# An RWKV time-mixing layer in 64-token chunks followed by a feed-forward block

A Trainium2 kernel in raw Bass, and a series of changes to it. Each change is traced through the code, then its result is given.

Each call of `attention` processes one chunk of 64 tokens for four batches, while the feed-forward work of the preceding chunk is interleaved through `ffn` calls; the first chunk runs with no feed-forward. The tensor engine (PE) writes PSUM banks that are handed out by the rings P, M, W, X and F. Each ring counts fills in a `*_full` semaphore and reads in one semaphore per kind of reader. The scalar engine (ACT) and the vector engine (DVE) empty the banks, the GpSimd engine (Pool) decays and updates the state S, and SP issues DMAs. Several SBUF buffers share bytes, such as KVM with D and KT with K1, so explicit waits order their uses.

## The inputs

The reference program's inputs, by name, type and shape:

~~~text
L0_attn_x: float32 [4, 2048, 512]
L0_attn_time_maa_x: float32 [1, 1, 512]
L0_attn_time_maa_w: float32 [1, 1, 512]
L0_attn_time_maa_k: float32 [1, 1, 512]
L0_attn_time_maa_v: float32 [1, 1, 512]
L0_attn_time_maa_r: float32 [1, 1, 512]
L0_attn_time_maa_g: float32 [1, 1, 512]
L0_attn_maa_w1: float32 [512, 160]
L0_attn_maa_w2: float32 [5, 32, 512]
L0_attn_time_decay: float32 [1, 1, 512]
L0_attn_td_w1: float32 [512, 64]
L0_attn_td_w2: float32 [64, 512]
L0_attn_u: float32 [16, 32]
L0_attn_Wr: float32 [512, 512]
L0_attn_Wk: float32 [512, 512]
L0_attn_Wv: float32 [512, 512]
L0_attn_Wg: float32 [512, 512]
L0_attn_Wo: float32 [512, 512]
L0_attn_ln_g: float32 [512]
L0_attn_ln_b: float32 [512]
L0_ffn_W_fc: float32 [2048, 512]
L0_ffn_ln_w: float32 [2048]
L0_ffn_ln_b: float32 [2048]
L0_ffn_W_proj: float32 [512, 2048]
~~~

## The kernel

This version passes the check below. Parts that the changes do not touch are left out, as marked.

~~~python
from contextlib import ExitStack
import numpy as np
import concourse.bass as bass
from concourse import mybir
F32 = mybir.dt.float32
F16 = mybir.dt.float16
U32 = mybir.dt.uint32
ALU = mybir.AluOpType
ACT = mybir.ActivationFunctionType
AX = mybir.AxisListType
B, T, C = 4, 2048, 512
HEADS, HD = 16, 32
HID = 2048
MIXR, DECR = 32, 64
CH = 64
COLS = B * CH
KC = C // 128
HPG = 128 // HD
MH = HID // 128
TILES = T // CH
PAIRS = B // 2
BLK = 32
GN_EPS = 1e-5 * 8 ** 2
LN_EPS = 1e-5
GAMMA_EPS = 1e-6
LEVELS = (2, 4, 8, 16)
MAA_X, MAA_W, MAA_K, MAA_V, MAA_R, MAA_G, DECAY, U, LN_G, LN_B = range(10)
NPAR = 10
MIX_PAR = (MAA_W, MAA_K, MAA_V, MAA_R, MAA_G)
W_R, W_K, W_V, W_G, W_O = range(5)
P_SEQ = [("td1", "act"), ("td20", "act"), ("td21", "act"), ("k0", "act"), ("k1", "act"), ("v0", "act"), ("v1", "act"),
         ("r0", "act"), ("r1", "act"), ("g0", "dve"), ("g1", "dve"), ("var", "act"), ("rb0", "dve"), ("rb1", "dve"),
         ("wo0", "dve"), ("wo1", "dve")]
M_SEQ = ([(f"{m}{g}", "dve") for m in ("mk", "mv", "mr", "mg") for g in range(2)]
         + [("w1a", "tanh"), ("w1b", "tanh"), ("mw0", "dve"), ("mw1", "dve")])
W_SEQ = [("l1_0", "dve"), ("l1_1", "dve"), ("l2", "dve"), ("l4", "dve"), ("l8", "dve"), ("l16", "dve"),
         ("l32_0", "act"), ("l32_1", "act"), ("xt0", "dve"), ("xt1", "dve")]
X_SEQ = [("kt0", "act"), ("kt1", "act"), ("kv0", "dve"), ("kv1", "dve"), ("kv2", "dve"), ("kv3", "dve")]
F_SEQ = [(f"{n}_{p}", e) for p in range(PAIRS)
         for n, e in (("fc0", "act"), ("fc1", "act"), ("fc2", "act"), ("fc3", "act"), ("pj", "product"), ("st", "stats"))]
RB_SEQ = {"l1_0": 0, "l1_1": 1, "l2": 0, "l4": 1, "l8": 0, "l16": 1, "l32": 0}
class Ring:
    def __init__(self, seq, depth, filled, emptied, before={}):
        self.names = [n for n, _ in seq]
        self.by = [e for _, e in seq]
        self.n, self.depth, self.filled, self.emptied = len(seq), depth, filled, emptied
        self.before = before
        assert self.n % depth == 0
    def bank(self, name):
        return self.names.index(name) % self.depth
    def full(self, it, name):
        return it * self.n + self.names.index(name) + 1 + self.before.get("filled", 0)
    def read(self, it, name):
        i = self.names.index(name)
        return it * self.by.count(self.by[i]) + self.by[:i + 1].count(self.by[i]) + self.before.get(self.by[i], 0)
    def wait_free(self, eng, it, name, first):
        i = self.names.index(name) - self.depth
        if i < 0 and first and "filled" not in self.before:
            return
        before = self.names[i % self.n]
        eng.wait_ge(self.emptied[self.by[i % self.n]], self.read(it if i >= 0 else it - 1, before))
class FeedForward:
    def __init__(self, alone, normalise=None, tokens=None, up=None, stats=None, down=None, bias=None, finish=None, normed=None, stored=None, late=None):
        self.alone, self.tokens, self.up, self.stats, self.down = alone, tokens, up, stats, down
        self.normalise, self.bias, self.finish, self.normed = normalise, bias, finish, normed
        self.late, self.stored = late, stored
def rwkv_ffn_kernel(nc, x_ch, x_tok, w_all, w1, w2a, w2b, td1, td2, par, wfc, wpj, ffn_wb, c_f32, c_mask, out,
                    tiles=TILES):
    with ExitStack() as ctx:
        def sb(name, shape, dt=F32):
            return ctx.enter_context(nc.sbuf_tensor(name, shape, dt))
        def sem(name):
            return ctx.enter_context(nc.semaphore(name))
        WALL = sb("WALL", [128, 5, KC, C])
# ... lines 75 to 79 left out
        PAR = sb("PAR", [128, KC, NPAR])
        WFC = sb("WFC", [128, KC, HID], F16)
        WPJ = sb("WPJ", [128, MH, C], F16)
        FWB = sb("FWB", [128, 2, MH])
        WSUM = sb("WSUM", [128, C])
        BSUM = sb("BSUM", [128, C])
        CF = sb("CF", [128, c_f32.shape[1]])
        CM = sb("CM", [128, c_mask.shape[1]], U32)
        o = 0
        IDENT = CF[:, o:o + 128]; o += 128
        BLKMASK = CF[:, o:o + 128]; o += 128
        ONES = CF[:, o:o + 128]; o += 128
        HEAD_MEAN = CF[:, o:o + HPG]; o += HPG
        MASK1 = CF[:, o:o + BLK]; o += BLK
        EPS = CF[:, o:o + 2]; o += 2
        ZERO = CF[:, o:o + 1]; o += 1
        MINUS_HALF = CF[:, o:o + 1]; o += 1
        ARENA1 = sb("ARENA1", [128, 8192])
        ARENA2 = sb("ARENA2", [128, 8192])
        RB = [ARENA1[:, 2048 * i:2048 * (i + 1)].rearrange("p (c h t) -> p c h t", c=KC, h=HPG) for i in range(2)]
        AB = ARENA1[:, 4096:6144].rearrange("p (h t) -> p h t", h=HEADS)
        A = ARENA1[:, 6144:7168]
        RSX = A.rearrange("p (q n) -> p q n", q=PAIRS)
        K1 = ARENA1[:, 7168:8192]
        KT = ARENA1[:, 7168:8192].rearrange("p (q n) -> p q n", q=PAIRS)
        S = ARENA2[:, 0:2048].rearrange("p (b c n) -> p b c n", b=B, c=KC)
        XF = [ARENA2[:, 2048 + 1024 * i:3072 + 1024 * i] for i in range(2)]
        YSB, YSQ = XF
        KM = ARENA2[:, 4096:5120]
        RM = ARENA2[:, 5120:6144]
        XTOK = KM.rearrange("p (h c) -> p h c", h=PAIRS)
        D = ARENA2[:, 6144:7168]
        G = ARENA2[:, 7168:8192]
        XT = sb("XT", [128, KC * B, CH + 1])
        XX = sb("XX", [128, KC * B, CH])
        TMA = sb("TMA", [128, COLS])
        TZTM = sb("TZTM", [DECR + MIXR, COLS])
        TZ, TMB = TZTM[0:DECR, :], TZTM[DECR:DECR + MIXR, :]
        TOT = {1: D}
        for n in (2, 4, 8, 16, 32, 64):
            TOT[n] = sb(f"TOT{n}", [128, KC * COLS // n])[:, :]
        V = sb("V", [128, PAIRS, C])
        KVM = D.rearrange("p (i n) -> p i n", i=2)
        RS = sb("RS", [128, PAIRS, KC, HPG])
        X1 = sb("X1", [128, PAIRS, C])
        BNS = sb("BNS", [128, PAIRS, 6])
        MV = sb("MV", [128, PAIRS, 2])
        RSTD = sb("RSTD", [128, PAIRS])
        XHI = sb("XHI", [128, PAIRS, KC, 128], F16)
        XLO = sb("XLO", [128, PAIRS, KC, 128], F16)
        GG = sb("GG", [128, 2, 2, 512])
        HHI = sb("HHI", [128, MH, 128], F16)
        HLO = sb("HLO", [128, MH, 128], F16)
        SUMS = sb("SUMS", [128, 2, 512])
        GR = sb("GR", [128, 2, 128])
        ST = sb("ST", [128, PAIRS, 4])
        FV, FSC = sb("FV", [128, PAIRS]), sb("FSC", [128, PAIRS])
        FBN = sb("FBN", [128, PAIRS, 6])
        FMV = sb("FMV", [128, PAIRS, 2])
        OSD = sb("OSD", [128, PAIRS])
        OUT = sb("OUT", [128, PAIRS, C])
        VHI, VLO = sb("VHI", [128, 2, MH], F16), sb("VLO", [128, 2, MH], F16)
        BELOW = [h[:, :, :].rearrange("p m t -> p (m t)") for h in (HHI, HLO)]
        PAUSE = sb("PAUSE", [1, 8])
        SC = sb("SC", [128, 32])
        AMAX = SC[:, 0:2]
        RED = GG[:, 0, 0, 0:256]
        VMEAN = GG[:, 1, 0, 0:KC * HEADS]
        psP = ctx.enter_context(nc.psum_tensor("psP", [128, 2, 512], F32))
        psW = ctx.enter_context(nc.psum_tensor("psW", [128, 2, 512], F32))
        psX = ctx.enter_context(nc.psum_tensor("psX", [128, 512], F32))
        psY = ctx.enter_context(nc.psum_tensor("psY", [128, 512], F32))
        psF = ctx.enter_context(nc.psum_tensor("psF", [128, 2, 512], F32))
# ... lines 153 to 180 left out
        P = Ring(P_SEQ, 2, p_full, {"act": p_act, "dve": p_dve})
        M = Ring(M_SEQ, 2, m_full, {"dve": m_dve, "tanh": tm_ready}, {"filled": 2, "dve": 2, "tanh": 2})
        M_BANKS = (psX, psY)
        W = Ring(W_SEQ, 2, w_full, {"act": w_act, "dve": w_dve})
        X = Ring(X_SEQ, 1, x_full, {"act": x_act, "dve": x_dve})
        F = Ring(F_SEQ, 2, f_full, {"act": f_act, "stats": f_stats, "product": f_product})
        xprev, xcur = XT[:, :, 0:CH], XT[:, :, 1:CH + 1]
        def cc(buf, c):
            return buf[:, c * COLS:(c + 1) * COLS]
        def halves(buf, n):
            v = buf.rearrange("p (q two n) -> p q two n", two=2, n=n)
            return v[:, :, 0, :], v[:, :, 1, :]
        def grow(v, n):
            return v.unsqueeze(2).broadcast_to([v.shape[0], v.shape[1], n])
        def rows(h):
            return slice(HD * h, HD * (h + 1))
        def level_queries(i, n, h):
            return (RB[i % 2][rows(h), :, h, :].rearrange("p c (q n) -> p c q n", n=n),
                    halves(RM[rows(h), :], n)[1].rearrange("p (c q) n -> p c q n", c=KC))
        NPL = len(LEVELS) + 2
        NWEIGHTS = 9
        POOL_PARTS = (2, 5, 7)
        def over_tiles(eng, attention, feed_forward):
            assert tiles > 2
            attention(0, True, None)
            attention(1, False, feed_forward(0, None))
            with eng.Fori(2, tiles) as it:
                attention(it, False, feed_forward(eng.snap(it - 1), eng.snap(it - 2)))
            feed_forward(tiles - 1, tiles - 2).alone()
# ... lines 210 to 237 left out
                def store(j, p):
                    sp.wait_ge(out_ready, PAIRS * j + p + 1)
                    sp.dma_start(out[j, :, p, :], OUT[:, p, :]).then_inc(out_stored, 16)
                def late():
                    if not first:
                        store(before, 1)
                def alone():
                    late()
                    store(j, 0)
                    store(j, 1)
# ... lines 248 to 251 left out
        def _(pe):
            pe.wait_ge(su_dve, 1)
            pe.wait_ge(const_in, 16 * 4)
            pe.matmul(psP[:, 0, 0:1], ONES, SC[:, 8:9], start=True, stop=True).then_inc(su_pe, 1)
            pe.wait_ge(su_dve, 2)
            pe.matmul(psP[:, 1, 0:1], ONES, SC[:, 9:10], start=True, stop=True).then_inc(su_pe, 1)
            pe.wait_ge(su_dve, 3)
            pe.transpose(psX[0:2, 0:128], SC[:, 10:12], IDENT).then_inc(su_pe, 1)
            pe.wait_ge(su_dve, 4)
            pe.matmul(psY[:, 0:1], ONES[0:2, :], SC[0:2, 14:15], start=True, stop=True)
            pe.matmul(psY[:, 1:2], ONES[0:2, :], SC[0:2, 15:16], start=True, stop=True).then_inc(su_pe, 1)
            def against_second(v):
                for m in range(MH):
                    for part, h in enumerate((VHI, VLO)):
                        mm = pe.matmul(psW[:, v, :], h[:, v, m:m + 1].broadcast_to([128, 128]), WPJ[:, m, :],
                                       start=(m == 0 and part == 0), stop=(m == MH - 1 and part == 1))
                mm.then_inc(su_pe, 1)
# ... lines 269 to 271 left out
            pe.wait_ge(weights_in, 16 * NWEIGHTS)
            pe.wait_ge(su_pool, 1)
            def tanh_argument(ps, lo, n):
                for k in range(KC):
                    mm = pe.matmul(ps, W1[:, k, lo:lo + n], cc(XF[1], k), start=(k == 0), stop=(k == KC - 1))
                return mm
            pe.wait_ge(xm_ready, 1)
            tanh_argument(psX[:, 0:COLS], 0, 4 * MIXR).then_inc(tm_first, 1)
            tanh_argument(psY[0:MIXR, 0:COLS], 4 * MIXR, MIXR).then_inc(tm_first, 1)
            against_second(1)
            def mix(t, f, name, wait_free):
                pe.wait_ge(tm_ready, M.read(t, "w1a" if f < 4 else "w1b"))
                lhs, rhs = (W2A[rows(f), :], TMA[rows(f), :]) if f < 4 else (W2B[:, :], TMB[:, :])
                for g in range(2):
# ... lines 286 to 292 left out
            def tile(it, first, ffn):
                def wait_free(name):
                    M.wait_free(pe, it, name, first)
# ... lines 296 to 341 left out
                pe.wait_ge(k1_even, 2 * it + 2)
                for p in range(PAIRS):
                    name = f"l1_{p}"
                    W.wait_free(pe, it, name, first)
                    pe.wait_ge(rb_dve, 7 * it + p + 1)
                    pe.wait_ge(rb_act, 7 * it + p + 1)
                    for c in range(KC):
                        for q in range(4):
                            o = 128 * p + BLK * q
                            mm = pe.matmul(psW[BLK * q:BLK * (q + 1), W.bank(name), 128 * c:128 * (c + 1)],
                                           cc(K1, c)[:, o:o + BLK], RB[p][:, c, :, BLK * q:BLK * (q + 1)],
                                           start=True, stop=True, skip_group_check=True)
                    mm.then_inc(w_full, 1)
                if ffn:
                    ffn.up(0, 3)
                channels("g", W_G, 4, 0, (1,))
                for i, n in enumerate(LEVELS):
                    name = f"l{n}"
                    W.wait_free(pe, it, name, first)
                    pe.wait_ge(k_scaled, NPL * it + i + 1)
                    pe.wait_ge(rb_act, 7 * it + i + 3)
                    pe.wait_ge(rb_dve, 7 * it + i + 3)
                    for c in range(KC):
                        for q in range(8):
                            o = 256 * (q // 4) + 64 * c
                            mm = pe.matmul(psW[BLK * (q % 4):BLK * (q % 4 + 1), W.bank(name), o:o + 64],
                                           cc(KM, c)[:, BLK * q:BLK * (q + 1)],
                                           RB[RB_SEQ[name]][:, c, :, 16 * q:16 * (q + 1)],
                                           start=True, stop=True, skip_group_check=True)
                    mm.then_inc(w_full, 1)
                    if ffn:
                        ffn.down(0, i)
                pe.wait_ge(k_scaled, NPL * it + 5)
                pe.wait_ge(rb_act, 7 * it + 7)
                pe.wait_ge(rb_dve, 7 * it + 7)
                for p in range(PAIRS):
                    name = f"l32_{p}"
                    W.wait_free(pe, it, name, first)
                    for c in range(KC):
                        for h in range(2):
                            b = 2 * p + h
                            mm = pe.matmul(psW[64 * h:64 * h + BLK, W.bank(name), 128 * c:128 * (c + 1)],
                                           cc(KM, c)[:, CH * b:CH * b + BLK], RB[0][:, c, :, BLK * b:BLK * (b + 1)],
                                           start=True, stop=True, skip_group_check=True)
                    mm.then_inc(w_full, 1)
                if ffn:
                    ffn.stats(0)
                def keys(p):
                    X.wait_free(pe, it, f"kt{p}", first)
                    for c in range(KC):
                        mm = pe.transpose(psX[:, 128 * c:128 * (c + 1)], cc(KM, c)[:, 128 * p:128 * (p + 1)], IDENT)
                    mm.then_inc(x_full, 1)
                def from_state(p):
                    if p:
                        pe.wait_ge(y_copied, 2 * it + 1)
                    elif not first:
                        pe.wait_ge(x_dve, X.read(it - 1, "kv3"))
                    for c in range(KC):
                        for h in range(2):
                            b = 2 * p + h
                            pe.matmul(psY[:, 128 * c + CH * h:128 * c + CH * (h + 1)], S[:, b, c, :],
                                      cc(RM, c)[:, CH * b:CH * (b + 1)], start=(c == 0 and h == 0), stop=False,
                                      skip_group_check=True)
                def from_chunk(p):
                    pe.wait_ge(ab_diag, 2 * it + p + 1)
                    pe.wait_ge(w_act, W.read(it, f"l32_{p}"))
                    for c in range(KC):
                        for h in range(HPG):
                            mm = pe.matmul(psY[rows(h), 128 * c:128 * (c + 1)], V[:, p, 128 * c + HD * h:128 * c + HD * (h + 1)],
                                           AB[:, HPG * c + h, :], start=False, stop=True, skip_group_check=True)
                    mm.then_inc(y_full, 1)
# ... lines 413 to 416 left out
                pe.wait_ge(p_act, P.read(it, "v1"))
                pe.wait_ge(su_pool, 2)
                if not first:
                    pe.wait_ge(s_ready, B * it)
                from_state(0)
                keys(1)
                from_chunk(0)
                if ffn:
                    ffn.up(1, 0)
                from_state(1)
                if ffn:
                    ffn.up(1, 1)
                from_chunk(1)
                def values(p):
                    for c in range(KC):
                        for h in range(2):
                            r = slice(CH * h, CH * (h + 1))
                            mm = pe.matmul((psX, psY)[h][:, 128 * c:128 * (c + 1)], KT[r, p, 128 * c:128 * (c + 1)],
                                           V[r, p, 128 * c:128 * (c + 1)], start=True, stop=True, skip_group_check=True)
                            if c == KC - 1:
                                mm.then_inc(x_full, 1)
                if ffn:
                    ffn.up(1, 2)
                pe.wait_ge(x_act, X.read(it, "kt1"))
                pe.wait_ge(y_copied, 2 * it + 2)
                values(0)
                if ffn:
                    ffn.up(1, 3)
                pe.wait_ge(x_dve, X.read(it, "kv0"))
                pe.wait_ge(x_dve, X.read(it, "kv1"))
                values(1)
                if ffn:
                    ffn.down(1, 0)
                pe.wait_ge(y_squared, 2 * it + 2)
                P.wait_free(pe, it, "var", first)
                for p in range(PAIRS):
                    for c in range(KC):
                        o = HEADS * p + HPG * c
                        mm = pe.matmul(psP[:, P.bank("var"), o:o + HPG], cc(YSQ, c)[:, 128 * p:128 * (p + 1)], HEAD_MEAN,
                                       start=True, stop=True, skip_group_check=True)
                mm.then_inc(p_full, 1)
                if ffn:
                    ffn.down(1, 1)
                    ffn.down(1, 2)
                pe.wait_ge(rs_inv, 2 * it + 2)
                for g in range(2):
                    P.wait_free(pe, it, f"rb{g}", first)
                    for c in range(2):
                        for p in range(PAIRS):
                            mm = pe.transpose(psP[:, P.bank(f"rb{g}"), COLS * c + 128 * p:COLS * c + 128 * (p + 1)],
                                              RSX[:, p, 128 * (2 * g + c):128 * (2 * g + c + 1)], IDENT)
                    mm.then_inc(p_full, 1)
                pe.wait_ge(xm_ready, it + 2)
                pe.wait_ge(x_dve, X.read(it, "kv3"))
                for name, lo, n in (("w1a", 0, 4 * MIXR), ("w1b", 4 * MIXR, MIXR)):
                    wait_free(name)
                    tanh_argument(M_BANKS[M.bank(name)][0:n, 0:COLS], lo, n).then_inc(m_full, 1)
                pe.wait_ge(z_ready, 2 * it + 2)
                for p in range(PAIRS):
                    P.wait_free(pe, it, f"wo{p}", first)
# ... lines 477 to 485 left out
            def feed_forward(j, before):
                first = before is None
                def tokens():
                    for p in range(PAIRS):
                        pe.wait_ge(x1_ready, 2 * j + p + 1)
                        W.wait_free(pe, j, f"xt{p}", first)
                        for c in range(KC):
                            mm = pe.transpose(psW[:, W.bank(f"xt{p}"), 128 * c:128 * (c + 1)], X1[:, p, 128 * c:128 * (c + 1)], IDENT)
                        mm.then_inc(w_full, 1)
                def up(p, g):
                    if g == 0:
                        pe.wait_ge(w_dve, W.read(j, f"xt{p}"))
                    name = f"fc{g}_{p}"
                    F.wait_free(pe, j, name, first)
                    for m in range(4):
                        for k in range(KC):
                            for part, x in enumerate((XHI, XLO)):
                                mm = pe.matmul(psF[:, F.bank(name), 128 * m:128 * (m + 1)],
                                               WFC[:, k, 128 * (4 * g + m):128 * (4 * g + m + 1)], x[:, p, k, :],
                                               start=(k == 0 and part == 0), stop=(k == KC - 1 and part == 1))
                    mm.then_inc(f_full, 1)
                def stats(p):
                    pe.wait_ge(sums_folded, 2 * j + p + 1)
                    F.wait_free(pe, j, f"st_{p}", first)
                    for i in range(2):
                        mm = pe.matmul(psF[:, F.bank(f"st_{p}"), i:i + 1], GR[:, i, :], ONES[:, 0:1], start=True, stop=True)
                    mm.then_inc(f_full, 1)
                def down(p, part):
                    pe.wait_ge(hlo_ready, 8 * j + 4 * p + part + 1)
                    if part == 0:
                        F.wait_free(pe, j, f"pj_{p}", first)
                    for m in range(MH // 4 * part, MH // 4 * (part + 1)):
                        for h in (HHI, HLO):
                            mm = pe.matmul(psF[:, F.bank(f"pj_{p}"), :], h[:, m, :], WPJ[:, m, :],
                                           start=(m == 0 and h is HHI), stop=(m == MH - 1 and h is HLO))
                    mm.then_inc(f_full if part == 3 else down_step, 1)
                def alone():
                    tokens()
                    for p in range(PAIRS):
                        for g in range(4):
                            up(p, g)
                        for part in range(4):
                            down(p, part)
                        stats(p)
# ... lines 530 to 532 left out
        def _(act):
            act.wait_ge(su_dve, 6)
            act.wait_ge(su_pool, 2)
            act.wait_ge(tm_first, 1)
            act.activation(TMA[:, :], psX[:, 0:COLS], ACT.Tanh).then_inc(tm_ready, 1)
            act.wait_ge(tm_first, 2)
            act.activation(TMB[:, :], psY[0:MIXR, 0:COLS], ACT.Tanh).then_inc(tm_ready, 1)
            def copy(o, i):
                return act.activation(o, i, ACT.Copy)
            def tile(it, first, ffn):
                act.wait_ge(p_full, P.full(it, "td1"))
                act.activation(TZ[:, :], psP[0:DECR, P.bank("td1"), 0:COLS], ACT.Tanh).then_inc(p_act, 1)
                if not first:
                    act.wait_ge(tot_ready, NPL * it)
                    act.wait_ge(r_scaled, NPL * it)
                    act.wait_ge(k_scaled, NPL * it)
                    act.wait_ge(s_ready, B * it)
                for g in range(2):
                    act.wait_ge(p_full, P.full(it, f"td2{g}"))
                    for c in range(2):
                        k = 2 * g + c
                        e = act.activation(cc(D, k), psP[:, P.bank(f"td2{g}"), COLS * c:COLS * (c + 1)], ACT.Exp,
                                           bias=PAR[:, k, DECAY:DECAY + 1])
                    e.then_inc(p_act, 1)
                act.wait_ge(p_act, P.read(it, "td21"))
                act.activation(D, D, ACT.Exp, scale=-1.0).then_inc(d_ready, 1)
                if ffn:
                    ffn.tokens()
                if not first:
                    act.wait_ge(x_full, X.full(it - 1, "kv3"))
                    act.wait_ge(p_dve, P.read(it - 1, "wo1"))
                for g in range(2):
                    act.wait_ge(p_full, P.full(it, f"k{g}"))
                    src = psP[:, P.bank(f"k{g}"), :]
                    copy(halves(K1[:, 512 * g:512 * (g + 1)], 1)[0], halves(src, 1)[0]).then_inc(k1_even, 1)
                    copy(KM[:, 512 * g:512 * (g + 1)], src).then_inc(p_act, 1)
                for p in range(PAIRS):
                    act.wait_ge(p_full, P.full(it, f"v{p}"))
                    if ffn and p == 0:
                        ffn.up(0, 0)
                    copy(V[:, p, :], psP[:, P.bank(f"v{p}"), :]).then_inc(p_act, 1)
                for g in range(2):
                    act.wait_ge(p_full, P.full(it, f"r{g}"))
                    if ffn and g == 0:
                        ffn.up(0, 1)
                    copy(RM[:, 512 * g:512 * (g + 1)], psP[:, P.bank(f"r{g}"), :]).then_inc(p_act, 1)
                act.wait_ge(p_act, P.read(it, "r1"))
                for p in range(PAIRS):
                    if not first:
                        act.wait_ge(w_full, W.full(it - 1, "l32_1" if p == 0 else "l16"))
                    for h in range(HPG):
                        e = copy(RB[p][rows(h), :, h, 1:128:2],
# ... lines 585 to 588 left out
                def gate(g):
                    act.wait_ge(p_full, P.full(it, f"g{g}"))
                    act.activation(G[:, 512 * g:512 * (g + 1)], psP[:, P.bank(f"g{g}"), :], ACT.Tanh, scale=0.5).then_inc(gate_tanh, 1)
                if not first:
                    act.wait_ge(z_ready, 2 * it)
                gate(0)
                for i, n in enumerate(LEVELS + (BLK,)):
                    act.wait_ge(r_scaled, NPL * it + i + 1)
                    act.wait_ge(w_full, W.full(it, W_SEQ[i][0]))
                    for h in range(HPG - 1):
                        dst, src = level_queries(i, n, h)
# ... lines 600 to 605 left out
                def matrices(p):
# ... lines 607 to 614 left out
                    e.then_inc(ab_diag, 1)
                    act.wait_ge(w_full, W.full(it, f"l32_{p}"))
                    for h in range(2):
                        r = slice(64 * h, 64 * h + BLK)
# ... lines 619 to 621 left out
                def squares(p):
                    act.wait_ge(y_copied, 2 * it + p + 1)
                    act.activation(YSQ.rearrange("p (c t) -> p c t", c=KC)[:, :, 128 * p:128 * (p + 1)],
                                   YSB.rearrange("p (c t) -> p c t", c=KC)[:, :, 128 * p:128 * (p + 1)], ACT.Square).then_inc(y_squared, 1)
                matrices(0)
                for q in range(PAIRS):
                    act.wait_ge(x_full, X.full(it, f"kt{q}"))
                    copy(KT[:, q, :], psX[:, :]).then_inc(x_act, 1)
                matrices(1)
                squares(0)
                if ffn:
                    ffn.up(1, 0)
                    ffn.up(1, 1)
                squares(1)
                if ffn:
                    for g in range(2, 4):
                        ffn.up(1, g)
                act.wait_ge(p_full, P.full(it, "var"))
                act.activation(RS[:, :, :, :], psP[:, P.bank("var"), 0:PAIRS * HEADS].rearrange("p (q c h) -> p q c h", q=PAIRS, c=KC),
                               ACT.Sqrt, bias=EPS[:, 0:1]).then_inc(p_act, 1)
                act.wait_ge(m_full, M.full(it, "w1a"))
                act.activation(TMA[:, :], M_BANKS[M.bank("w1a")][:, 0:COLS], ACT.Tanh).then_inc(tm_ready, 1)
                act.wait_ge(m_full, M.full(it, "w1b"))
                act.activation(TMB[:, :], M_BANKS[M.bank("w1b")][0:MIXR, 0:COLS], ACT.Tanh).then_inc(tm_ready, 1)
            def feed_forward(j, before):
                first = before is None
                def tokens():
                    for p in range(PAIRS):
                        act.wait_ge(w_full, W.full(j, f"xt{p}"))
                        copy(XHI[:, p, :, :], psW[:, W.bank(f"xt{p}"), :].rearrange("p (c t) -> p c t", c=KC)).then_inc(xhi_ready, 1)
                def up(p, g):
                    u = 4 * p + g
                    act.wait_ge(f_full, F.full(j, f"fc{g}_{p}"))
                    if u >= 2 or not first:
                        act.wait_ge(hlo_ready, 8 * j + u - 1)
                        act.wait_ge(sums_added, 3 * (PAIRS * j + p) + (-1, 0, 1, 1)[g])
                    act.activation(GG[:, u % 2, 0, :], psF[:, F.bank(f"fc{g}_{p}"), :], ACT.Gelu).then_inc(f_act, 1)
                    act.wait_ge(f_act, 8 * j + u + 1)
                    if p or not first:
                        if g == 3:
                            act.wait_ge(f_full, F.full(j if p else j - 1, f"pj_{1 - p}"))
                        else:
                            act.wait_ge(down_step, 6 * j + 3 * p - 2 + g)
                    for m in range(4):
                        k = 4 * g + m
                        e = act.activation(HHI[:, k, :], GG[:, u % 2, 0, 128 * m:128 * (m + 1)], ACT.Copy, scale=FWB[:, 0, k:k + 1])
                    e.then_inc(hhi_ready, 1)
                    act.activation(GG[:, u % 2, 1, :], GG[:, u % 2, 0, :], ACT.Square).then_inc(g_squared, 1)
                def alone():
                    tokens()
                    for p in range(PAIRS):
                        for g in range(4):
                            up(p, g)
# ... lines 675 to 677 left out
        def _(pool):
# ... lines 679 to 683 left out
                pool.wait_ge(raw_in[k], 16)
                pool.tensor_scalar(BELOW[1], arena[:, 2048 * (k % 4):2048 * (k % 4 + 1)], SC[:, 20 + i:21 + i], None,
                                   ALU.is_lt).then_inc(below_ready, 1)
            pool.wait_ge(quantised, 4)
            pool.memset(ARENA1[:, 0:6144], 0.0).then_inc(su_pool, 1)
            pool.wait_ge(quantised, 8)
            pool.memset(ARENA2[:, 0:2048], 0.0).then_inc(su_pool, 1)
            pool.wait_ge(su_dve, 6)
            pool.wait_ge(su_pool, 2)
            def inverse_root(v):
                return pool.tensor_tensor(v, v, MINUS_HALF.broadcast_to([128, v.shape[1]]), ALU.pow)
            def tile(it, first, ffn):
                pool.wait_ge(xt_in, 16 * (it + 1))
# ... lines 697 to 710 left out
                def decay(b):
                    pool.wait_ge(y_full, 2 * it + b // 2 + 1)
                    tot = TOT[64].rearrange("p (c b) -> p b c", b=B)[:, b, :]
                    pool.tensor_tensor(S[:, b, :, :], S[:, b, :, :], grow(tot, 128), ALU.mult).then_inc(s_decayed, 1)
                def update(b):
                    pool.wait_ge(s_decayed, B * it + b + 1)
                    pool.wait_ge(x_dve, X.read(it, f"kv{b}"))
                    pool.tensor_tensor(S[:, b, :, :], S[:, b, :, :], KVM[:, b % 2, :].rearrange("p (c n) -> p c n", c=KC),
                                       ALU.add).then_inc(s_ready, 1)
                pool.wait_ge(tot_ready, NPL * it + 6)
                decay(0)
# ... lines 722 to 735 left out
                def bias():
                    if not first:
                        pool.wait_ge(out_stored, 16 * PAIRS * j)
                    for p in range(PAIRS):
                        pool.wait_ge(x1_ready, PAIRS * j + p + 1)
                        pool.tensor_tensor(OUT[:, p, :], X1[:, p, :], BSUM[:, :], ALU.add).then_inc(x1_biased, 1)
                def scale_root(j, p):
                    pool.wait_ge(st_step, 4 * (PAIRS * j + p) + 3)
                    inverse_root(FV[:, p:p + 1]).then_inc(root_taken, 1)
                def out_root(j, p):
                    pool.wait_ge(o_step, 3 * (PAIRS * j + p) + 3)
                    inverse_root(OSD[:, p:p + 1]).then_inc(root_taken, 1)
                def late():
                    if not first:
                        scale_root(before, 1)
                        out_root(before, 1)
                def alone():
                    late()
                    bias()
                    for p in range(PAIRS):
                        scale_root(j, p)
                        out_root(j, p)
# ... lines 758 to 760 left out
        def _(dve):
            def after_wait(i):
                dve.memset(PAUSE[:, i:i + 1], 0.0)
            dve.wait_ge(const_in, 16 * 4)
            for i, arena in enumerate((ARENA1, ARENA2)):
# ... lines 766 to 772 left out
                dve.tensor_reduce(SC[:, 8 + i:9 + i], RED[:, 128 * i:128 * (i + 1)], AX.X, ALU.add).then_inc(su_dve, 1)
            dve.tensor_reduce(SC[:, 10:12], FWB[:, :, :], AX.X, ALU.max, apply_absolute_value=True).then_inc(su_dve, 1)
            dve.wait_ge(su_pe, 3)
            dve.tensor_reduce(SC[0:2, 12:13], psX[0:2, 0:128], AX.X, ALU.max).then_inc(setup_step, 1)
            dve.wait_ge(setup_step, 3)
            dve.tensor_scalar(SC[0:2, 14:16], IDENT[0:2, 0:2], SC[0:2, 12:13], None, ALU.mult).then_inc(su_dve, 1)
            dve.wait_ge(su_pe, 4)
            dve.tensor_scalar(AMAX, psY[:, 0:2], 1e-30, None, ALU.max).then_inc(setup_step, 1)
            dve.wait_ge(setup_step, 4)
            dve.reciprocal(SC[:, 2:4], AMAX).then_inc(setup_step, 1)
            dve.wait_ge(setup_step, 5)
            dve.tensor_scalar(FWB[:, 0, :], FWB[:, 0, :], SC[:, 2:3], None, ALU.mult)
            dve.tensor_scalar(FWB[:, 1, :], FWB[:, 1, :], SC[:, 3:4], None, ALU.mult).then_inc(setup_step, 1)
            for i in range(2):
                dve.wait_ge(su_pe, i + 1)
# ... lines 788 to 823 left out
            def differences(it):
                dve.wait_ge(xt_in, 16 * (it + 1))
                dve.tensor_tensor(XX[:, :, :], xprev, xcur, ALU.subtract).then_inc(xx_ready, 1)
# ... lines 827 to 845 left out
            def decay_input(t, before):
                mix(t, 0, "mw", before)
                dve.wait_ge(m_dve, M.read(t, "mw1"))
                v = XF[0].rearrange("p (q t) -> p q t", t=CH)
                dve.tensor_tensor(v, v, xcur, ALU.add).then_inc(xf_ready, 1)
# ... lines 851 to 856 left out
            def tile(it, first, ffn):
# ... lines 858 to 871 left out
                def queries(i, n):
                    dve.wait_ge(r_scaled, NPL * it + i + 1)
                    dve.wait_ge(w_full, W.full(it, W_SEQ[i][0]))
                    dst, src = level_queries(i, n, HPG - 1)
                    dve.tensor_copy(dst, src).then_inc(rb_dve, 1)
# ... lines 877 to 936 left out
                for p in range(PAIRS):
                    dve.wait_ge(y_full, 2 * it + p + 1)
                    dve.tensor_copy(YSB.rearrange("p (c t) -> p c t", c=KC)[:, :, 128 * p:128 * (p + 1)],
                                    psY[:, :].rearrange("p (c t) -> p c t", c=KC)).then_inc(y_copied, 1)
                    if ffn and p == 0:
                        ffn.up(1, 0)
                for b in range(B):
                    dve.wait_ge(x_full, X.full(it, f"kv{b}"))
                    if b >= 2 or not first:
                        dve.wait_ge(s_ready, B * it + b - 1)
                    dve.tensor_tensor(KVM[:, b % 2, :].rearrange("p (c n) -> p c n", c=KC), (psX, psY)[b % 2][:, :].rearrange("p (c n) -> p c n", c=KC),
                                      BLKMASK.unsqueeze(1).broadcast_to([128, KC, 128]), ALU.mult).then_inc(x_dve, 1)
                    if ffn and b == 1:
                        ffn.up(1, 1)
# ... lines 951 to 956 left out
                differences(it + 1)
                dve.wait_ge(p_full, P.full(it, "var"))
                mixed_by_x(it + 1)
                dve.wait_ge(p_act, P.read(it, "var"))
# ... lines 961 to 963 left out
                dve.tensor_copy(RSX.rearrange("p q (h j) -> p (q h) j", j=HD),
                                grow(RS[:, :, :, :].rearrange("p q c h -> p (q c h)"), HD)).then_inc(rs_inv, 1)
                if ffn:
                    ffn.stats(1)
                dve.wait_ge(y_copied, 2 * it + 2)
                for g in range(2):
                    dve.wait_ge(p_full, P.full(it, f"rb{g}"))
                    v = YSB[:, 512 * g:512 * (g + 1)]
                    dve.tensor_tensor(v, v, psP[:, P.bank(f"rb{g}"), :], ALU.mult).then_inc(p_dve, 1)
# ... lines 973 to 982 left out
                for p in range(PAIRS):
                    dve.wait_ge(p_full, P.full(it, f"wo{p}"))
                    dve.tensor_tensor(X1[:, p, :], psP[:, P.bank(f"wo{p}"), :], XTOK[:, p, :], ALU.add).then_inc(p_dve, 1)
                    dve.wait_ge(p_dve, P.read(it, f"wo{p}"))
# ... lines 987 to 994 left out
            def feed_forward(j, before):
                first = before is None
                def normalise():
                    dve.wait_ge(rstd_ready, j + 1)
                    for p in range(PAIRS):
                        dve.tensor_scalar(X1[:, p, :], X1[:, p, :], MV[:, p, 0:1], RSTD[:, p:p + 1],
                                          ALU.subtract, ALU.mult).then_inc(x1_ready, 1)
                def tokens():
                    for p in range(PAIRS):
                        dve.wait_ge(xhi_ready, 2 * j + p + 1)
                        dve.tensor_tensor(XLO[:, p, :, :], psW[:, W.bank(f"xt{p}"), :].rearrange("p (c t) -> p c t", c=KC),
                                          XHI[:, p, :, :], ALU.subtract).then_inc(w_dve, 1)
# ... lines 1007 to 1013 left out
                    else:
                        dve.wait_ge(sums_added, n)
                        e = dve.tensor_tensor(SUMS[:, :, :], SUMS[:, :, :], GG[:, g % 2, :, :], ALU.add)
                    e.then_inc(sums_added, 1)
                def up(p, g):
                    u = 4 * p + g
                    dve.wait_ge(hhi_ready, 8 * j + u + 1)
                    for m in range(4):
                        k = 4 * g + m
                        e = dve.scalar_tensor_tensor(out=HLO[:, k, :], in0=GG[:, u % 2, 0, 128 * m:128 * (m + 1)], scalar=FWB[:, 0, k:k + 1],
                                                     in1=HHI[:, k, :], op0=ALU.mult, op1=ALU.subtract)
                    e.then_inc(hlo_ready, 1)
                    if g:
                        add(p, g)
                def stats(p):
                    dve.wait_ge(sums_added, 3 * (PAIRS * j + p) + 3)
                    dve.tensor_reduce(GR[:, :, :], SUMS[:, :, :].rearrange("p s (m t) -> p s t m", m=4), AX.X, ALU.add).then_inc(sums_folded, 1)
                def finish(j, p):
                    st, s = ST[:, p, :], 4 * (PAIRS * j + p)
                    dve.wait_ge(f_full, F.full(j, f"st_{p}"))
                    dve.tensor_scalar(st[:, 0:2], psF[:, F.bank(f"st_{p}"), 0:2], 1.0 / HID, None, ALU.mult).then_inc(f_stats, 1)
                    dve.wait_ge(f_stats, F.read(j, f"st_{p}"))
# ... lines 1036 to 1049 left out
                def normed(j, p):
                    dve.wait_ge(f_product, F.read(j, f"pj_{p}"))
                    dve.bn_stats(FBN[:, p, :], OUT[:, p, :]).then_inc(o_step, 1)
                    dve.wait_ge(o_step, 3 * (PAIRS * j + p) + 1)
# ... lines 1054 to 1057 left out
                def stored(j, p):
                    dve.wait_ge(root_taken, 2 * (PAIRS * j + p) + 2)
                    dve.tensor_scalar(OUT[:, p, :], OUT[:, p, :], FMV[:, p, 0:1], OSD[:, p:p + 1],
                                      ALU.subtract, ALU.mult).then_inc(out_ready, 1)
                def late():
                    if not first:
                        finish(before, 1)
                        normed(before, 1)
                        stored(before, 1)
                def alone():
                    normalise()
                    tokens()
                    late()
                    for p in range(PAIRS):
                        for g in range(4):
                            up(p, g)
                        stats(p)
                        finish(j, p)
                        normed(j, p)
                        stored(j, p)
# ... lines 1078 to 1080 left out
def _constants():
# ... lines 1082 to 1088 left out
    eps = np.tile(np.array([[GN_EPS, LN_EPS, 0.0, -0.5]]), (128, 1))
# ... lines 1090 to 1095 left out
def kernel(**inputs):
# ... lines 1097 to 1099 left out
    def by_part(w):
        return w.reshape(-1, 128, w.shape[-1]).transpose(1, 0, 2)
# ... lines 1102 to 1122 left out
    args = [nc.dram_tensor(k, a.shape, mybir.dt.from_np(a.dtype), kind="ExternalInput").ap() for k, a in arrays.items()]
    args.append(nc.dram_tensor("out", (TILES, 128, PAIRS, C), F32, kind="ExternalOutput").ap())
# ... lines 1125 to 1129 left out
~~~

## The check

Each version is built for the chip and then run in the instruction-level simulator with its race detector on. The run must end, and the outputs must be finite and agree with the reference within bounds. A version can fail by a data race (a PSUM bank conflict among them), a semaphore race, a deadlock, NaN or inf, wrong values, a read of memory that it has not written, or a refusal by the build. The simulator fills memory that was never written with NaN and refuses most reads of bytes that still belong to an earlier tile.

## Change 1, to the kernel above

~~~diff
--- before.py
+++ after.py
@@ -657,15 +657,6 @@
                         act.wait_ge(sums_added, 3 * (PAIRS * j + p) + (-1, 0, 1, 1)[g])
                     act.activation(GG[:, u % 2, 0, :], psF[:, F.bank(f"fc{g}_{p}"), :], ACT.Gelu).then_inc(f_act, 1)
                     act.wait_ge(f_act, 8 * j + u + 1)
-                    if p or not first:
-                        if g == 3:
-                            act.wait_ge(f_full, F.full(j if p else j - 1, f"pj_{1 - p}"))
-                        else:
-                            act.wait_ge(down_step, 6 * j + 3 * p - 2 + g)
-                    for m in range(4):
-                        k = 4 * g + m
-                        e = act.activation(HHI[:, k, :], GG[:, u % 2, 0, 128 * m:128 * (m + 1)], ACT.Copy, scale=FWB[:, 0, k:k + 1])
-                    e.then_inc(hhi_ready, 1)
                     act.activation(GG[:, u % 2, 1, :], GG[:, u % 2, 0, :], ACT.Square).then_inc(g_squared, 1)
                 def alone():
                     tokens()
@@ -1017,6 +1008,16 @@
                     e.then_inc(sums_added, 1)
                 def up(p, g):
                     u = 4 * p + g
+                    dve.wait_ge(f_act, 8 * j + u + 1)
+                    if p or not first:
+                        if g == 3:
+                            dve.wait_ge(f_full, F.full(j if p else j - 1, f"pj_{1 - p}"))
+                        else:
+                            dve.wait_ge(down_step, 6 * j + 3 * p - 2 + g)
+                    for m in range(4):
+                        k = 4 * g + m
+                        e = dve.tensor_scalar(HHI[:, k, :], GG[:, u % 2, 0, 128 * m:128 * (m + 1)], FWB[:, 0, k:k + 1], None, ALU.mult)
+                    e.then_inc(hhi_ready, 1)
                     dve.wait_ge(hhi_ready, 8 * j + u + 1)
                     for m in range(4):
                         k = 4 * g + m
~~~

The change moves the scaled write of HHI in the feed-forward `up` from the scalar engine to the vector engine, together with its waits on `f_full` and `down_step` and its increment of `hhi_ready`. Two things are to be checked: whether each quarter of HHI is overwritten only after the matmuls of `down` have read it, and whether GG keeps its GELU values until the vector engine has read them.

`down(p, part)` reads quarter `part` of HHI. Parts 0 to 2 raise `down_step`, three per pair, and part 3 raises `f_full`. Before it writes quarter g, in every pair but the very first, DVE waits for `6 * j + 3 * p - 2 + g`, which equals 3(2j + p − 1) + g + 1: part g of the preceding pair. For g = 3 with p = 1 it waits for that pair's `pj`; with p = 0, `finish(before, 1)` has already made DVE wait for `f_full` at the count of `st_1`, which `down(1, 3)`, issued after `stats(1)`, reaches. The increment sits on a part's last matmul, and the Trainium skill's TensorE page states that matmuls complete in program order, so every reader of the quarter is done. DVE already stood at `hhi_ready` for these same events, so its queue gains no new dependence.

Slot `u % 2` of GG is filled by the Gelu of step u, whose `f_act` count 8j + u + 1 DVE now awaits. The next Gelu into that slot is step u + 2, and it waits for `hlo_ready` at 8j + u + 1. That count comes from step u's last HLO instruction, which stands behind the `hhi_ready` wait and therefore behind the four `tensor_scalar` reads. `Square` writes only plane 1. Both places hold.

Verdict: it passes the check.

Result: the version passed the check.

## Change 2, on top of change 1

~~~diff
--- before.py
+++ after.py
@@ -431,22 +431,20 @@
                     for c in range(KC):
                         for h in range(2):
                             r = slice(CH * h, CH * (h + 1))
-                            mm = pe.matmul((psX, psY)[h][:, 128 * c:128 * (c + 1)], KT[r, p, 128 * c:128 * (c + 1)],
-                                           V[r, p, 128 * c:128 * (c + 1)], start=True, stop=True, skip_group_check=True)
-                            if c == KC - 1:
+                            o = BLK * (PAIRS * c + p)
+                            for g in range(HPG):
+                                n = slice(128 * c + HD * g, 128 * c + HD * (g + 1))
+                                mm = pe.matmul((psX, psY)[h][rows(g), o:o + HD], KT[r, p, n], V[r, p, n],
+                                               start=True, stop=True, skip_group_check=True)
+                            if p == PAIRS - 1 and c == KC - 1:
                                 mm.then_inc(x_full, 1)
-                if ffn:
-                    ffn.up(1, 2)
+                pe.wait_ge(su_pool, 2)
                 pe.wait_ge(x_act, X.read(it, "kt1"))
                 pe.wait_ge(y_copied, 2 * it + 2)
                 values(0)
-                if ffn:
-                    ffn.up(1, 3)
-                pe.wait_ge(x_dve, X.read(it, "kv0"))
-                pe.wait_ge(x_dve, X.read(it, "kv1"))
                 values(1)
                 if ffn:
-                    ffn.down(1, 0)
+                    ffn.up(1, 2)
                 pe.wait_ge(y_squared, 2 * it + 2)
                 P.wait_free(pe, it, "var", first)
                 for p in range(PAIRS):
@@ -456,6 +454,8 @@
                                        start=True, stop=True, skip_group_check=True)
                 mm.then_inc(p_full, 1)
                 if ffn:
+                    ffn.up(1, 3)
+                    ffn.down(1, 0)
                     ffn.down(1, 1)
                     ffn.down(1, 2)
                 pe.wait_ge(rs_inv, 2 * it + 2)
~~~

The change makes `values` compute only the 32-by-32 head blocks at packed columns of psX and psY, increments `x_full` only for the last pair, and moves feed-forward calls around the variance matmuls. Two things are to be checked: whether `x_full` reaches every count that `X.full` gives for kv0 to kv3, and whether the columns of psX and psY read into KVM are those `values` writes.

`X_SEQ` has six names, so in tile 0 `X.full` gives 3, 4, 5 and 6 for kv0 to kv3. `keys(0)` and `keys(1)` bring `x_full` to 2. `values(0)` adds nothing, because `if p == PAIRS - 1 and c == KC - 1:` is false there, and `values(1)` adds two, one for each h. The count stops at 4. DVE passes b = 0 and b = 1, then waits for 5 at b = 2.

PE issues the variance matmuls and stops at `pe.wait_ge(rs_inv, 2 * it + 2)`, which needs 2. The RSX copy that raises `rs_inv` stands behind the KVM loop in DVE's program. PE's next `x_full` increment belongs to the next tile's `keys`, behind this wait. DVE waits for PE and PE waits for DVE: a deadlock.

`o = BLK * (PAIRS * c + p)` places the results in columns 0 to 255, while DVE reads all 512 columns in four groups of 128 under BLKMASK. That is a second fault, giving wrong values, but the run never ends to have them compared.

Verdict: it deadlocks.

Result: the version deadlocked.

~~~text
DeadlockException: Deadlock detected!
simulate(): machine quiescent with 9 timeline(s) still parked — deadlock:
  Core 0: PE waits for DVE, DVE waits for PE.
  The program has branches, so an instruction said to be still to come may never run.
  Core 0: PE is stuck at I-696 (EventSemaphore, just before kernel.py:466): rs_inv (Sem155) is 0 and must be >= 2. DVE I-4077 (Reciprocal, kernel.py:952) would add 1, but comes 11 instructions after I-4062, where DVE is stuck; 5 more instructions would add to it.
  Core 0: DVE is stuck at I-4062 (EventSemaphore, just before kernel.py:938): x_full (Sem127) is 4 and must be >= 5. PE I-1241 (Matmult, kernel.py:392) would add 1, but comes 490 instructions after I-696, where PE is stuck; 7 more instructions would add to it.
[cut]
~~~

## Change 3, on top of change 1

~~~diff
--- before.py
+++ after.py
@@ -345,8 +345,8 @@
                     W.wait_free(pe, it, name, first)
                     pe.wait_ge(rb_dve, 7 * it + p + 1)
                     pe.wait_ge(rb_act, 7 * it + p + 1)
-                    for c in range(KC):
-                        for q in range(4):
+                    for q in range(4):
+                        for c in range(KC):
                             o = 128 * p + BLK * q
                             mm = pe.matmul(psW[BLK * q:BLK * (q + 1), W.bank(name), 128 * c:128 * (c + 1)],
                                            cc(K1, c)[:, o:o + BLK], RB[p][:, c, :, BLK * q:BLK * (q + 1)],
@@ -361,8 +361,8 @@
                     pe.wait_ge(k_scaled, NPL * it + i + 1)
                     pe.wait_ge(rb_act, 7 * it + i + 3)
                     pe.wait_ge(rb_dve, 7 * it + i + 3)
-                    for c in range(KC):
-                        for q in range(8):
+                    for q in range(8):
+                        for c in range(KC):
                             o = 256 * (q // 4) + 64 * c
                             mm = pe.matmul(psW[BLK * (q % 4):BLK * (q % 4 + 1), W.bank(name), o:o + 64],
                                            cc(KM, c)[:, BLK * q:BLK * (q + 1)],
@@ -377,9 +377,9 @@
                 for p in range(PAIRS):
                     name = f"l32_{p}"
                     W.wait_free(pe, it, name, first)
-                    for c in range(KC):
-                        for h in range(2):
-                            b = 2 * p + h
+                    for h in range(2):
+                        b = 2 * p + h
+                        for c in range(KC):
                             mm = pe.matmul(psW[64 * h:64 * h + BLK, W.bank(name), 128 * c:128 * (c + 1)],
                                            cc(KM, c)[:, CH * b:CH * b + BLK], RB[0][:, c, :, BLK * b:BLK * (b + 1)],
                                            start=True, stop=True, skip_group_check=True)
@@ -427,26 +427,21 @@
                 if ffn:
                     ffn.up(1, 1)
                 from_chunk(1)
-                def values(p):
+                pe.wait_ge(x_act, X.read(it, "kt1"))
+                for b in range(B):
+                    if b == 1:
+                        pe.wait_ge(y_copied, 2 * it + 2)
+                    elif b > 1:
+                        pe.wait_ge(x_dve, X.read(it, f"kv{b - 2}"))
+                    r = slice(CH * (b % 2), CH * (b % 2 + 1))
                     for c in range(KC):
-                        for h in range(2):
-                            r = slice(CH * h, CH * (h + 1))
-                            mm = pe.matmul((psX, psY)[h][:, 128 * c:128 * (c + 1)], KT[r, p, 128 * c:128 * (c + 1)],
-                                           V[r, p, 128 * c:128 * (c + 1)], start=True, stop=True, skip_group_check=True)
-                            if c == KC - 1:
-                                mm.then_inc(x_full, 1)
-                if ffn:
-                    ffn.up(1, 2)
-                pe.wait_ge(x_act, X.read(it, "kt1"))
-                pe.wait_ge(y_copied, 2 * it + 2)
-                values(0)
-                if ffn:
-                    ffn.up(1, 3)
-                pe.wait_ge(x_dve, X.read(it, "kv0"))
-                pe.wait_ge(x_dve, X.read(it, "kv1"))
-                values(1)
-                if ffn:
-                    ffn.down(1, 0)
+                        mm = pe.matmul((psX, psY)[b % 2][:, 128 * c:128 * (c + 1)], KT[r, b // 2, 128 * c:128 * (c + 1)],
+                                       V[r, b // 2, 128 * c:128 * (c + 1)], start=True, stop=True, skip_group_check=True)
+                    mm.then_inc(x_full, 1)
+                    if ffn and b < 2:
+                        ffn.up(1, 2 + b)
+                    elif ffn and b == 2:
+                        ffn.down(1, 0)
                 pe.wait_ge(y_squared, 2 * it + 2)
                 P.wait_free(pe, it, "var", first)
                 for p in range(PAIRS):
~~~

The change reorders the loops of the psW score matmuls and issues the key-value matmuls batch by batch, each with its own wait and feed-forward calls between them. Two things are to be checked: whether psX and psY are rewritten only after their previous contents have been read, and whether the waits inside `ffn.up` and `ffn.down` can be met before the later batches are issued.

Batch 0 writes psX after `x_act` has reached kt1, so ACT has copied the keys out. Batch 1 writes psY after `y_copied` reaches 2it + 2, DVE's second copy of Y. Batches 2 and 3 wait for `x_dve` at 4it + 1 and 4it + 2, raised by the DVE multiplies that read psX and psY. `x_full` rises once per batch, giving 6it + 3 to 6it + 6. The reordered score matmuls are each `start=True, stop=True` on their own block, and the last one issued carries `w_full`; matmuls complete in program order. No bank is rewritten early.

`ffn.up(1, 2)` and `ffn.up(1, 3)` need `f_act` 8j + 5 and 8j + 6, Gelus whose banks PE filled before `from_chunk(1)`. `ffn.down(1, 0)`, now ahead of batch 3, needs `hlo_ready` 8j + 5, from DVE's `up(1, 0)` after its first Y copy, and `f_act` 8j + 7. That Gelu needs `sums_added` 6j + 4, from DVE's `up(1, 1)`, which follows b = 1. Batches 0 and 1 are already issued, so none of these waits needs batch 3 and no circle forms.

Verdict: it passes the check.

Result: the version passed the check.
